# A change to a kernel

A Trainium2 kernel in raw Bass. Each change is traced through the code before it is run; then its result is given, and at the end why.

## The inputs

From the reference program:

~~~python
kernel_name = 'mk_adaln_d2_jaxref_r8_4f6504'
~~~

The reference program's inputs, by name, type and shape:

~~~text
L0_attn_x: float32 [1, 2048, 256]
L0_attn_wq: float32 [256, 256]
L0_attn_wk: float32 [256, 256]
L0_attn_wv: float32 [256, 256]
L0_attn_wo: float32 [256, 256]
L0_ffn_W: float32 [256, 256]
L0_ffn_bias: float32 [256]
L0_ffn_rw1: float32 [64, 256]
L0_ffn_rb1: float32 [64]
L0_ffn_rw2: float32 [32, 64]
L0_ffn_rb2: float32 [32]
L0_ffn_A: float32 [16, 16, 256]
L0_ffn_B: float32 [16, 256, 16]
L0_ffn_gates: float32 [16]
L0_c: float32 [1, 256]
L0_wmod: float32 [256, 1536]
L1_attn_slope_rate: float32 [16, 1, 1]
L1_attn_Wqkv: float32 [6144, 256]
L1_attn_Wg: float32 [2048, 256]
L1_attn_norm_w: float32 [2048]
L1_attn_Wo: float32 [256, 2048]
L1_ffn_W_up: float32 [1024, 256]
L1_ffn_W_gate: float32 [1024, 256]
L1_ffn_W_down: float32 [256, 1024]
L1_c: float32 [1, 256]
L1_wmod: float32 [256, 1536]
~~~

## The kernel

This version passes the check below. Parts that the changes do not touch are left out, as marked.

~~~python
from contextlib import ExitStack
import concourse.bass as bass
from concourse import mybir
F32 = mybir.dt.float32
F32R = mybir.dt.float32r
BF16 = mybir.dt.bfloat16
U32 = mybir.dt.uint32
ALU = mybir.AluOpType
ACT = mybir.ActivationFunctionType
AX = mybir.AxisListType
P = 128
S = 2048
D = 256
KD = D // P
TILES = S // P
GT = 4
GROUPS = TILES // GT
GN = GT * P
# ... lines 19 to 63 left out
class Norm:
    def __init__(self, nc, ctx, name, ident, eps, banks, before=0):
# ... lines 66 to 71 left out
        self.ident, self.eps, self.banks = ident, eps, banks
# ... lines 73 to 93 left out
    def tensor(self, nc, pe, sem):
        pe.wait_ge(sem["ln_xn"], self.nth)
        for k in range(KD):
            for t in range(GT):
                last = nc.tensor.transpose(self.banks[k][:, t * P:(t + 1) * P],
                                           self.xn[:, t, k * P:(k + 1) * P], self.ident[:])
# ... lines 100 to 121 left out
def modulation(nc, bank, x, ident, eps, mods, gates, ins):
    with ExitStack() as c:
# ... lines 124 to 132 left out
        sem = Stage(nc, c, "mod", "c", "wm0", "wm1", "ident", "x", "silu", "rep", "row", "signed", "abs", "vec")
        gate_at = ((1, 0), (2, D))
        own_at = ((0, 0, 4), (1, D, 2), (2, 0, 2))
        with nc.Block() as block:
            @block.sync
            def _(sp):
                for l in range(2):
                    sp.dma_start(cT[:, l, :], ins[f"c{l}"]).then_inc(sem["c"], 16)
                for l in range(2):
                    sp.dma_start(wm[:, l], ins[f"wmod{l}"]).then_inc(sem[f"wm{l}"], 16)
                    if l == 0:
                        sp.dma_start(ident[:], ins["ident"]).then_inc(sem["ident"], 16)
# ... lines 145 to 167 left out
            def _(v):
# ... lines 169 to 176 left out
                v.wait_ge(sem["ident"], 16)
                for l in range(2):
                    done = 0
                    for b, at, blocks in own_at:
                        v.wait_ge(sem["row"], 3 * l + b + 1)
                        src = bank[3 * l + b][:, at:at + blocks * P].rearrange("p (n q) -> p n q", q=P)
                        chain.did(nc.vector.tensor_tensor(own[:, l, done:done + blocks, :], src,
                                                          ident[:].unsqueeze(1).to_broadcast([P, blocks, P]), ALU.mult))
# ... lines 185 to 197 left out
class Stacks:
    def __init__(self, nc, ctx, bank, dram):
        self.nc, self.bank, self.dram = nc, bank, dram
# ... lines 201 to 220 left out
        at = slice(g * GN, (g + 1) * GN)
# ... lines 222 to 228 left out
    def load(self, eng, side, g, j, done):
        at = slice(j * GN, (j + 1) * GN)
        dst = (self.q, self.k)[side]
        src = self.dram[side, g * HG:(g + 1) * HG, :, at].rearrange("(pair hh) r s -> hh r pair s", hh=2)
# ... lines 233 to 241 left out
def rope_front(nc, bank, x, v_all, stacks, ident, eps, mods, ins):
    with ExitStack() as c:
        sb = lambda n, s, dt=F32: c.enter_context(nc.sbuf_tensor(f"rf_{n}", s, dt))
        norm = Norm(nc, c, "rf", ident, eps, bank[0:2])
# ... lines 246 to 263 left out
        with nc.Block() as block:
# ... lines 265 to 285 left out
            def _(gp):
                chain = Chain(gp, sem["pool"])
                for hh in range(2):
                    chain.link(nc.gpsimd.memset(stacks.k[hh * 64 + 32:hh * 64 + 64].bitcast(F32), 1.0))
                chain.link(nc.gpsimd.memset(stacks.vg[:], 0.0))
                chain.link(nc.gpsimd.memset(stacks.vg[:, :, :, :, DK:DK + 1], 1.0))
                gp.wait_ge(sem["mask"], 32)
                chain.link(nc.gpsimd.tensor_copy(stacks.mask[:], mask_f[:]))
                nc.gpsimd.tensor_copy(stacks.idm[:], idm_f[:])
        sem.clear()
        def turn(g, first=False, last=False):
            with nc.Block() as block:
                @block.vector
                def _(v):
                    chain = Chain(v, sem["vec"])
                    if not first:
                        stacks.low_parts(v, g - 1)
                    for t in range(GT):
                        v.wait_ge(sem["qk"], t + 1)
                        chain.did(nc.vector.tensor_tensor(pairs(straight[:, t % 2, :]), pairs(bank[2 + t % 2][:]),
                                                          table(cos, g, t), ALU.mult))
                        chain.link(nc.vector.tensor_tensor(pairs(crossed[:, t % 2, :]),
                                                           pairs(bank[2 + t % 2][:])[:, :, :, ::-1],
                                                           table(sin, g, t), ALU.mult))
                        nc.vector.tensor_tensor(turned[:, t, :], straight[:, t % 2, :], crossed[:, t % 2, :],
                                                ALU.add).then_inc(sem["turned"], 1)
                        if t == 1 and not last:
                            norm.moments(nc, v, chain, sem, rows(g + 1))
                        if t == 2 and not last:
                            norm.normalize(nc, v, chain, sem, rows(g + 1))
                    if not last:
                        norm.modulate(nc, None, v, sem, hT, factor, shift)
                @block.scalar
                def _(a):
                    if not first:
                        stacks.high_parts(a, g - 1)
                    for i in range(GT // 2):
                        if i == 1 and not last:
                            norm.scalar_std(nc, a, sem)
                        a.wait_ge(sem["v"], i + 1)
                        nc.scalar.copy(v_all[:, bass.ds(g * GT + 2 * i, 2), :],
                                       bank[i][:].rearrange("p (t n) -> p t n", t=2)).then_inc(sem["vcopy"], 1)
                    if not last:
                        norm.modulate(nc, a, None, sem, hT, factor, shift)
                @block.tensor
                def _(pe):
                    def turn_tile(t):
                        pe.wait_ge(sem["turned"], t + 1)
                        for j in range(4):
                            nc.tensor.transpose(bank[4 + j][:, t * P:(t + 1) * P],
                                                turned[:, t, j * P:(j + 1) * P], ident[:])
                    for i in range(GT // 2):
                        for t in (2 * i, 2 * i + 1):
                            if i:
                                turn_tile(t - 2)
                            for k in range(KD):
                                mm = nc.tensor.matmul(bank[2 + t % 2][:], hT[:, k, t * P:(t + 1) * P], wqk[:, k, :],
                                                      start=(k == 0), stop=(k == KD - 1))
                            mm.then_inc(sem["qk"], 1)
                        for t in (2 * i, 2 * i + 1):
                            for k in range(KD):
                                mm = nc.tensor.matmul(bank[i][:, (t % 2) * D:(t % 2 + 1) * D],
                                                      hT[:, k, t * P:(t + 1) * P], wv[:, k, :],
                                                      start=(k == 0), stop=(k == KD - 1))
                        mm.then_inc(sem["v"], 1)
                        if i == 0 and not first:
                            pe.wait_ge(stacks.sem["parts"], 4 * g)
                    turn_tile(2)
                    if not last:
                        pe.wait_ge(sem["vcopy"], GT // 2)
                        norm.tensor(nc, pe, sem)
                    turn_tile(3)
                if not first:
                    @block.sync
                    def _(sp):
                        stacks.store_chunk(sp, g - 1)
                        if g >= 2:
                            stacks.load_chunk(sp, g - 2)
            sem.clear()
        turn(0, first=True)
        for g in range(1, GROUPS - 1):
            turn(g)
        turn(GROUPS - 1, last=True)
# ... lines 369 to 374 stand in the diff
    return [(t, p, pr, GN if p < cq else P * (t + 1))
            for t in range(GT) for p in range(cq + 1) for pr in range(HG // 2)]
class Plan:
    pair = staticmethod(lambda w: 0.012 + 0.437e-3 * w)
    reduce = staticmethod(lambda w: 0.085 + 1.016e-3 * w)
    exp = staticmethod(lambda w: 0.065 + 0.84e-3 * w)
    values = staticmethod(lambda w: 0.09 + 1.66e-3 * w)
    SWITCH, MASKS, SEEN, FREE, TURN, ROWS, CUT, LOAD = 0.1, 0.14, 0.2, 0.1, 0.5, 3.2, 1.0, 30.0
    def __init__(self, steps):
        self.steps = steps
# ... lines 385 to 391 stand in the diff
        self.banks, self.exps, self.av, self.exped = [0.0] * MB, [0.0] * SB, [0.0] * NB, []
        self.part, self.row, self.sum, self.group_done = {}, {}, {}, {}
    def width(self, b):
        s, kb = self.blocks[b]
        return GN - max(0, kb - GT * self.steps[s][1]) * P
    def bank_taken(self, until):
        self.banks = self.banks[1:] + [until + self.FREE]
    def starts(self):
        out = {}
        if self.m < len(self.maxima):
            g = self.steps[self.maxima[self.m][0]][0]
            if g < 2 or g - 2 in self.group_done:
                out["max"] = max(self.banks[1], self.group_done[g - 2] + self.LOAD if g >= 2 else 0.0)
        if self.shifted in self.part:
            out["shift"] = max(self.banks[0], self.part[self.shifted])
        if self.turned in self.sum:
            out["turn"] = max(self.banks[0], self.sum[self.turned])
        if self.e < 2 * len(self.blocks):
            b, half = divmod(self.e, 2)
            s, kb = self.blocks[b]
            if s in self.row and b < self.b + NB:
                out["exp"] = max(self.exps[1], 0.0 if kb or half else self.row[s])
        if self.b < self.e // 2:
            s, kb = self.blocks[self.b]
            if kb or self.summed >= s:
                out["values"] = max(self.exped[self.b] + (self.CUT if kb >= GT * self.steps[s][1] else 0.0),
                                    self.sum[s - 1] if s and not kb else 0.0)
        return {kind: max(at, self.pe) for kind, at in out.items()}
    def urgency(self, kind, at):
        if kind == "values":
            return (0.0, 1.0, 0.5, 0.0, -1.0)[self.e // 2 - self.b]
        return {"max": self.dve - at - 1.2, "exp": self.act - at - 0.8, "shift": -2.0, "turn": 1.0}[kind]
    def take(self, kind, at, again=0):
# ... lines 425 to 430 stand in the diff
            self.pe = at + (1 + again) * self.pair(piece[3]) + (self.MASKS if piece[1] == self.steps[s][1] else 0.0)
            for _ in range(2):
                self.dve = max(self.dve, self.pe + self.SEEN) + self.reduce(piece[3])
                self.bank_taken(self.dve)
            self.m += 1
            if self.m == len(self.maxima) or self.maxima[self.m][0] != s:
                self.dve += 0.2
                self.part[s] = self.dve + 0.9
        elif kind == "shift":
            self.order.append(("shift", self.shifted))
            self.pe = at + self.TURN
            self.act = max(self.act, self.pe + self.SEEN) + 0.55
            self.bank_taken(self.act)
            self.row[self.shifted] = self.act + self.ROWS
            self.shifted += 1
        elif kind == "turn":
            self.order.append(("turn", self.turned))
            self.pe = at + self.TURN
            self.dve = max(self.dve, self.pe + self.SEEN) + 0.65
            self.bank_taken(self.dve)
            self.turned += 1
        elif kind == "exp":
            b, half = divmod(self.e, 2)
            self.order.append(("exp", *self.blocks[b], half))
            self.pe = at + self.pair(self.width(b))
            if b >= NB:
                self.act = max(self.act, self.av[b - NB - self.b] + self.SEEN)
            for _ in range(2):
                self.act = max(self.act, self.pe + self.SEEN) + self.exp(self.width(b))
                self.exps = self.exps[1:] + [self.act + self.FREE]
            self.e += 1
            if half:
                self.exped.append(self.act + self.FREE)
        else:
            s, kb = self.blocks[self.b]
            w = self.width(self.b)
            if kb and w > HALF and not self.half:
                self.half = 1
                self.order.append(("values", s, kb, 0))
                self.pe = at + self.values(HALF)
                return
            self.order.append(("values", s, kb, 1))
            self.pe = at + self.values(w - HALF if self.half else w)
            self.half = 0
            self.av = self.av[1:] + [self.pe + 0.1]
            self.b += 1
            if self.b == len(self.blocks) or self.blocks[self.b][0] != s:
                if s == self.last_step[self.steps[s][0]]:
                    self.group_done[self.steps[s][0]] = self.pe
    def spare(self, at, starts):
# ... lines 481 to 486 stand in the diff
            self.order.append(("sums", s))
            self.act = max(self.act, self.av[-1] + self.SEEN) + 0.5
            self.sum[s] = self.act + self.SEEN
            self.summed += 1
def attention_order(steps):
    plan = Plan(steps)
    while plan.turned < len(steps):
        plan.take_sums()
        starts = plan.starts()
# ... lines 496 to 504 stand in the diff
        sb = lambda n, s, dt=F32: c.enter_context(nc.sbuf_tensor(f"ra_{n}", s, dt))
        qst, kst, vg, idm, mask = stacks.q, stacks.k, stacks.vg, stacks.idm, stacks.mask
        prob = sb("prob", [P, NB, HG, GN])
        sums = sb("sums", [P, 2, GN])
        pm = sb("pm", [P, 2, GT, HG, GROUPS])
        negm = sb("negm", [P, len(steps), GT, HG])
        mp = sb("mp", [P, len(steps), GT, HG, 2], F32R)
        srow = sb("srow", [2 * HG, 2, GN])
        rec = sb("rec", [P, 2, GT, HG])
        loads = [f"load{g}" for g in range(2, HGROUPS)]
        sem = Stage(nc, c, "ra", *loads, "vg", "cut", "pm", "red", "neg", "mp", "trm", "evac",
                    "rows0", "rows1", "sc", "exp", "av", "avs", "trn", "norm", "vec", "pool")
        PM, ST, AV = bank[0:MB], bank[MB:MB + SB], bank[7]
        first_piece = [sum(len(pieces(cq)) for _, cq in steps[:s]) for s in range(len(steps) + 1)]
        first_block = [sum(GT * (cq + 1) for _, cq in steps[:s]) for s in range(len(steps) + 1)]
        last_step = {gi: s for s, (gi, _) in enumerate(steps)}
        first_step = {gi: s for s, (gi, _) in reversed(list(enumerate(steps)))}
        freed = []
        counts = {"red": 0, "evac": 0, "norm": 0}
        for entry in order:
            if entry[0] in BANKS:
                by = {"max": "red", "shift": "evac", "turn": "norm"}[entry[0]]
                for _ in range(BANKS[entry[0]]):
                    counts[by] += 1
                    freed.append((by, counts[by]))
        def take_bank(pe, n):
            if n >= MB:
                by, count = freed[n - MB]
                pe.wait_ge(sem[by], count)
            return PM[n % MB]
        def next_loads():
            due, at = [], {}
            for n, entry in enumerate(order):
                if entry[0] == "values" and entry[3]:
                    s, kb = entry[1:3]
                    gi, cq = steps[s]
                    if s == last_step[gi] and kb == GT * (cq + 1) - 1 and gi + 2 < HGROUPS:
                        due += [(gi + 2, side, q, s) for q in range(GROUPS) for side in (1, 0)]
                    elif due:
                        at[n] = due.pop(0)
            return at
        with nc.Block() as block:
            @block.sync
            def _(sp):
                stacks.load_chunk(sp, GROUPS - 2)
                stacks.store_chunk(sp, GROUPS - 1)
                stacks.load_chunk(sp, GROUPS - 1)
                at_entry = next_loads()
                for n, entry in enumerate(order):
                    if entry[0] == "shift":
                        s = entry[1]
                        gi, cq = steps[s]
                        rows = sem[f"rows{s % 2}"]
                        sp.wait_ge(sem["evac"], s + 1)
                        if s >= 2:
                            sp.wait_ge(rows, 64 * (s // 2))
                        for h in range(HG):
                            to = (h % 2) * 64 + TERMS
                            sp.dma_start(qst[to:to + 2, gi % 2, h // 2, cq * GN:(cq + 1) * GN].bitcast(F32),
                                         srow[2 * h:2 * h + 2, s % 2, :]).then_inc(rows, 16)
                    if n in at_entry:
                        g, side, q, s = at_entry[n]
                        sp.wait_ge(sem["av"], first_block[s + 1])
                        stacks.load(sp, side, g, q, sem[f"load{g}"])
            @block.gpsimd
            def _(gp):
                chain = Chain(gp, sem["pool"])
                def take_values(g):
                    src = v_all[:, :, g * (HG * DK):(g + 1) * (HG * DK)]
                    nc.gpsimd.tensor_copy(vg[:, g % 2, :, :, 0:DK], src.rearrange("p t (h d) -> p t h d", h=HG))\
                      .then_inc(sem["vg"], 1)
                def maxima_parts(s):
                    gp.wait_ge(sem["neg"], s + 1)
                    m, to = negm[:, s], mp[:, s]
                    chain.link(nc.gpsimd.tensor_copy(to[:, :, :, 0], m))
                    nc.gpsimd.tensor_tensor(to[:, :, :, 1], m, to[:, :, :, 0].bitcast(F32),
                                            ALU.subtract).then_inc(sem["mp"], 1)
                take_values(0)
                take_values(1)
                n = 0
                for entry in order:
# ... lines 586 to 605 left out
            def _(v):
                chain = Chain(v, sem["vec"])
                stacks.low_parts(v, GROUPS - 1)
                def reduce_piece(s, piece, n, at, last):
# ... lines 610 to 612 left out
                    for hh in range(2):
                        v.wait_ge(sem["pm"], 2 * n + hh + 1)
                        nc.vector.tensor_reduce(pm[:, s % 2, t, 2 * pr + hh, p:p + 1], PM[(at + hh) % MB][:, 0:w], AX.X,
# ... lines 616 to 620 left out
                def normalize(s, at):
                    gi, cq = steps[s]
                    v.wait_ge(sem["trn"], s + 1)
                    tr = PM[at % MB].rearrange("p (t h w) -> p t h w", t=GT, h=HG)
# ... lines 625 to 627 left out
                    dst = attn[:, cq * GT:(cq + 1) * GT, gi * (HG * DK):(gi + 1) * (HG * DK)]
# ... lines 629 to 632 left out
                for entry in order:
# ... lines 634 to 641 left out
            def _(a):
                stacks.high_parts(a, GROUPS - 1)
                e = at = 0
                for entry in order:
                    if entry[0] == "shift":
# ... lines 647 to 650 left out
                        nc.scalar.copy(srow[:, s % 2, :], PM[at % MB][0:2 * HG, :]).then_inc(sem["evac"], 1)
# ... lines 652 to 662 left out
                    if entry[0] == "sums":
                        s = entry[1]
                        a.wait_ge(sem["av"], first_block[s + 1])
                        if s >= 2:
                            a.wait_ge(sem["trn"], s - 1)
                        nc.scalar.copy(sums[:, s % 2, :], AV[:]).then_inc(sem["avs"], 1)
                    at += BANKS.get(entry[0], 0)
            @block.tensor
            def _(pe):
                def score_piece(s, piece, again, at):
                    t, p, pr, w = piece
                    gi, cq = steps[s]
                    if piece == pieces(cq)[0]:
                        if gi >= 2 and s == first_step[gi]:
                            pe.wait_ge(sem[f"load{gi}"], GROUPS * CHUNK_LOADS)
                        for j in range(cq + 1):
                            if gi < 2:
                                pe.wait_ge(stacks.sem[f"g{gi}c{j}"], CHUNK_LOADS)
                    out = [take_bank(pe, at + hh) for hh in range(2)]
                    for n in range(again + 1):
                        for hh in range(2):
                            on = slice(hh * 64, hh * 64 + TERMS)
                            last = nc.tensor.matmul(out[hh][:, 0:w],
                                                    qst[on, gi % 2, pr, cq * GN + t * P:cq * GN + (t + 1) * P],
                                                    kst[on, gi % 2, pr, p * GN:p * GN + w], start=True,
                                                    stop=(p < cq or n < again))
                            if p < cq and n == again:
                                last.then_inc(sem["pm"], 1)
                    if p == cq:
                        for j in range(2):
                            for hh in range(2):
                                on = slice(hh * 64, hh * 64 + 64)
                                last = nc.tensor.matmul(out[hh][:, w - P:w], idm[on, j, :], mask[on, j, :],
                                                        start=False, stop=(j == 1))
                                if j == 1:
                                    last.then_inc(sem["pm"], 1)
                def turn_maxima(s, at):
                    pe.wait_ge(sem["mp"], s + 1)
                    out = take_bank(pe, at)
                    for t in range(GT):
                        last = nc.tensor.transpose(out[0:2 * HG, t * P:(t + 1) * P],
                                                   mp[:, s, t].rearrange("p h w -> p (h w)").bitcast(F32), ident[:])
                    last.then_inc(sem["trm"], 1)
                def scores(s, kb, pr, e):
                    gi, cq = steps[s]
                    off = max(0, kb - GT * cq) * P
                    if kb == 0 and pr == 0:
                        pe.wait_ge(sem[f"rows{s % 2}"], 64 * (s // 2 + 1))
                    for hh in range(2):
                        if e + hh >= SB:
                            pe.wait_ge(sem["exp"], e + hh - SB + 1)
                        elif e + hh == 0:
                            pe.wait_ge(stacks.sem["parts"], 4 * GROUPS)
                        on = slice(hh * 64, hh * 64 + TERMS + 2)
                        nc.tensor.matmul(ST[(e + hh) % SB][:, off:GN], kst[on, gi % 2, pr, kb * P:(kb + 1) * P],
                                         qst[on, gi % 2, pr, cq * GN + off:(cq + 1) * GN],
                                         start=True, stop=True).then_inc(sem["sc"], 1)
                def values(s, kb, half):
                    gi, cq = steps[s]
                    off = max(0, kb - GT * cq) * P
                    first = off + HALF if kb and GN - off > HALF else off
                    on = slice(off, first) if half == 0 else slice(first, GN)
                    b = first_block[s] + kb
                    pe.wait_ge(sem["exp"], HG * (b + 1))
                    if kb >= GT * cq:
                        pe.wait_ge(sem["cut"], GT * s + kb - GT * cq + 1)
                    if kb == 0:
                        pe.wait_ge(sem["vg"], gi + 1)
                    if kb == 0 and s:
                        pe.wait_ge(sem["avs"], s)
                    for h in range(HG):
                        last = nc.tensor.matmul(AV[h * VW:(h + 1) * VW, on], vg[:, gi % 2, kb, h, :],
                                                prob[:, b % NB, h, on], start=(kb == 0),
                                                stop=(kb == GT * (cq + 1) - 1), skip_group_check=True)
                    if half:
                        last.then_inc(sem["av"], 1)
                def turn_sums(s, at):
                    pe.wait_ge(sem["avs"], s + 1)
                    out = take_bank(pe, at)
                    for t in range(GT):
# ... lines 743 to 748 stand in the diff
                        score_piece(*entry[1:], at)
                    if entry[0] == "shift":
                        turn_maxima(entry[1], at)
                    if entry[0] == "exp":
                        scores(entry[1], entry[2], entry[3], e)
                        e += 2
                    if entry[0] == "values":
                        values(*entry[1:])
                    if entry[0] == "turn":
                        turn_sums(entry[1], at)
                    at += BANKS.get(entry[0], 0)
        sem.clear()
def routed_ffn(nc, bank, x, attn, ident, eps, mods, gates, ins):
    with ExitStack() as c:
        sb = lambda n, s, dt=F32: c.enter_context(nc.sbuf_tensor(f"ff_{n}", s, dt))
        norm = Norm(nc, c, "ff", ident, eps, bank[0:2])
        hT = sb("hT", [P, KD, GN])
        stage = sb("stage", [P, GT, D])
        aT = sb("aT", [P, KD, GN])
        wo = sb("wo", [P, KD, D])
        wbase = sb("wbase", [P, KD, 2 * D])
        wexp = sb("wexp", [P, KD, D])
        rw1 = sb("rw1", [P, KD, RHID])
        rw2 = sb("rw2", [RHID, EXPERTS])
        rb1 = sb("rb1", [RHID, 1])
        vrows = sb("rows", [1, 2, EXPERTS])
        brow = sb("brow", [1, EXPERTS])
        bias = sb("bias", [1, D])
        gbias = sb("gbias", [P, D])
        res = sb("res", [P, GT, D])
        ones = sb("ones", [1, P])
        iota = sb("iota", [P, EXPERTS])
        sig = sb("sig", [RHID, GN])
        r1 = sb("r1", [RHID, GN])
        logit = sb("logit", [P, GT, EXPERTS])
        top = sb("top", [P, GT, 8])
        topi = sb("topi", [P, GT, 8], U32)
        topf = sb("topf", [P, GT, 2])
        gap = sb("gap", [P, 2, GT])
        sm = sb("sm", [P, 2, GT])
        coef = sb("coef", [P, 2, GT, EXPERTS])
        wxa = sb("wxa", [P, GT, D])
        wxaT = sb("wxaT", [P, KD, GN])
        upd = sb("upd", [P, GT, D])
        sem = Stage(nc, c, "ff", *LN_SEMS, "wo", "load", "stage", "atr", "aT", "y", "h1", "sig", "r1", "logit",
                    "gap", "sm", "base", "wxa", "wtr", "wxaT", "res", "ones", "bias")
        loads = (("wbase", wbase), ("wexp", wexp), ("rw1", rw1), ("rw2", rw2), ("rb1", rb1),
                 ("rows", vrows), ("bias", bias), ("iota", iota))
        rows = lambda g: x[:, bass.ds(g * GT, GT), :]
        two = lambda ap: ap.rearrange("p (t n) -> p t n", t=2)
        def take_attention(a, g):
            nc.scalar.copy(stage[:], attn[:, bass.ds(g * GT, GT), :]).then_inc(sem["stage"], 1)
        def turn_attention(pe):
            pe.wait_ge(sem["stage"], 1)
            for k in range(KD):
                for t in range(GT):
                    last = nc.tensor.transpose(bank[k][:, t * P:(t + 1) * P],
                                               stage[:, t, k * P:(k + 1) * P], ident[:])
                last.then_inc(sem["atr"], 1)
        def copy_attention(a):
            for k in range(KD):
                a.wait_ge(sem["atr"], k + 1)
                nc.scalar.copy(aT[:, k, :], bank[k][:]).then_inc(sem["aT"], 1)
        def project_out(pe):
            pe.wait_ge(sem["aT"], KD)
            for t in range(GT):
                for k in range(KD):
                    last = nc.tensor.matmul(bank[t // 2][:, (t % 2) * D:(t % 2 + 1) * D],
                                            aT[:, k, t * P:(t + 1) * P], wo[:, k, :],
                                            start=(k == 0), stop=(k == KD - 1))
                if t % 2:
                    last.then_inc(sem["y"], 1)
        def add_attention(v, chain, g):
            for i in range(GT // 2):
                v.wait_ge(sem["y"], i + 1)
                chain.did(nc.vector.tensor_tensor(upd[:, 2 * i:2 * i + 2, :], two(bank[i][:]),
                                                  gates[:, 0, 0:1, :].to_broadcast([P, 2, D]), ALU.mult))
            chain.settle()
            chain.link(nc.vector.tensor_tensor(rows(g), rows(g), upd[:], ALU.add))
            norm.moments(nc, v, chain, sem, rows(g))
# ... lines 829 to 871 left out
        def turn(g, first=False, last=False):
            with nc.Block() as block:
# ... lines 874 to 891 left out
                def _(pe):
# ... lines 893 to 917 left out
                    for k in range(KD):
                        for t in range(GT):
                            mm = nc.tensor.transpose(bank[2 + k][:, t * P:(t + 1) * P],
                                                     wxa[:, t, k * P:(k + 1) * P], ident[:])
# ... lines 922 to 981 left out
def decay_front(nc, bank, x, hT, first, ident, eps, mods, x_dram, ins):
    with ExitStack() as c:
        norms = [Norm(nc, c, f"df{g}", ident, eps, bank[2 * g:2 * g + 2], before=g) for g in range(GROUPS)]
# ... lines 985 to 1034 left out
def decay_attention(nc, bank, x, hT, first, ident, gates, x_dram, ins):
    with ExitStack() as c:
# ... lines 1037 to 1071 left out
        def split_weights(kind, a=None, gp=None, ve=None):
            at = columns[kind]
            if a is not None:
                nc.scalar.copy(w[0][:, :, at], raw[:, :, at]).then_inc(sem["wh"], 1)
            if gp is not None:
                gp.wait_ge(sem["wh"], list(columns).index(kind) + 1)
                nc.gpsimd.tensor_tensor(w[1][:, :, at], raw[:, :, at], w[0][:, :, at].bitcast(F32),
                                        ALU.subtract)
            if ve is not None:
                ve.wait_ge(sem["wh"], list(columns).index(kind) + 1)
# ... lines 1082 to 1087 left out
        def load_pair(sp, pair, done):
            sp.dma_start(raw[:], ins["wpair"][bass.ds(pair, 1)].rearrange("o p k n -> (o p) k n")).then_inc(done, 16)
        with nc.Block() as block:
# ... lines 1091 to 1099 left out
            def _(a):
                for kind in columns:
                    split_weights(kind, a=a)
# ... lines 1103 to 1109 left out
        def wide(kind, h):
            return [(kind, h, j) for j in range(GROUPS)]
# ... lines 1112 to 1131 left out
        with nc.Fori(0, PAIRS) as pr:
            with nc.Block() as block:
# ... lines 1134 to 1140 left out
                def _(a):
# ... lines 1142 to 1148 left out
                    def drain(some):
                        for item in some:
                            kind, h, j = item
# ... lines 1152 to 1158 left out
                            if kind == "g" and n >= 2:
# ... lines 1160 to 1162 left out
                            if kind == "v":
                                dst = v[:, j:j + 2, :].rearrange("p t n -> p (t n)")
                            else:
                                at = slice(j * GN, (j + 1) * GN)
                                dst = {"q": qT[:, at], "k": kT[:, at], "g": gT[:, n % 2, :]}[kind]
                            f, scale = (ACT.Tanh, 0.5) if kind == "g" else (ACT.Silu, 1.0)
# ... lines 1169 to 1204 left out
                def _(pe):
                    def project(item):
                        kind, h, j = item
# ... lines 1208 to 1211 left out
                        if kind == "v":
# ... lines 1213 to 1217 left out
                        else:
                            at = (column[kind] + h) * D1
# ... lines 1220 to 1223 left out
                    def turn_keys(h, j):
# ... lines 1225 to 1230 left out
                        for t in range(GT):
                            b = j * GT + t
                            last = nc.tensor.transpose(KTR[:, t * P:(t + 1) * P], kT[:, b * P:(b + 1) * P], ident[:])
# ... lines 1234 to 1446 left out
def ternary_ffn(nc, bank, x, ident, eps, mods, gates, ins, out):
    with ExitStack() as c:
        sb = lambda n, s, dt=F32: c.enter_context(nc.sbuf_tensor(f"tf_{n}", s, dt))
        norm = Norm(nc, c, "tf", ident, eps, bank[0:2])
# ... lines 1451 to 1464 left out
        sem = Stage(nc, c, "tf", *LN_SEMS, "load", "load2", "load3", "abs", "ones", "sum", "half", "wd", "up", "gate", "silu",
# ... lines 1466 to 1476 left out
        with nc.Block() as block:
# ... lines 1478 to 1493 left out
            def _(v):
# ... lines 1495 to 1499 left out
                for i in range(3):
                    one = slice(i, i + 1)
                    v.wait_ge(sem["sum"], i + 1)
# ... lines 1503 to 1511 left out
            def _(pe):
                norm.tensor(nc, pe, sem)
                pe.wait_ge(sem["ones"], 1)
                for i in range(3):
                    pe.wait_ge(sem["abs"], i + 1)
                    nc.tensor.matmul(bank[2 + i][:, 0:1], ones[:], asum[:, i:i + 1], start=True, stop=True)\
                      .then_inc(sem["sum"], 1)
# ... lines 1519 to 1564 left out
                                                      start=(e == 0 and p == 0), stop=(e == KE - 1 and p == 1))
                @block.scalar
                def _(a):
                    for e in range(KE + 1):
                        if e < KE:
                            a.wait_ge(sem["up"], e + 1)
                            if e >= 2:
                                a.wait_ge(sem["hid"], e - 1)
                            nc.scalar.activation(act[:, e % 2, :], bank[2 + e % 2][:], ACT.Silu,
                                                 scale=scale[:, 0:1]).then_inc(sem["silu"], 1)
                        if e:
                            a.wait_ge(sem["hid"], e)
                            nc.scalar.copy(hids[0][:, e - 1, :], hid[:, (e - 1) % 2, :]).then_inc(sem["hidh"], 1)
                    if not last:
                        norm.scalar_std(nc, a, sem)
                        norm.modulate(nc, a, None, sem, h, factor, shift)
                        norm.split(nc, a, None, sem, h, *parts(g + 1))
                @block.gpsimd
                def _(gp):
                    for e in range(KE):
                        gp.wait_ge(sem["hidh"], e + 1)
                        nc.gpsimd.tensor_tensor(hids[1][:, e, :], hid[:, e % 2, :], hids[0][:, e, :].bitcast(F32),
                                                ALU.subtract).then_inc(sem["hidl"], 1)
                @block.vector
                def _(v):
                    chain = Chain(v, sem["vec"])
                    for e in range(KE):
                        v.wait_ge(sem["silu"], e + 1)
                        v.wait_ge(sem["gate"], e + 1)
                        if e >= 2:
                            v.wait_ge(sem["hidl"], e - 1)
                        nc.vector.scalar_tensor_tensor(hid[:, e % 2, :], bank[4 + e % 2][:], scale[:, 1:2],
                                                       act[:, e % 2, :], ALU.mult, ALU.mult).then_inc(sem["hid"], 1)
                        if e in (1, 3) and not first:
                            finish(v, chain, g - 1, (e // 2,))
                        if e == 5 and not last:
                            norm.moments(nc, v, chain, sem, rows(g + 1))
                        if e == 3 and first:
                            round_weights(v, 2).then_inc(sem["wd"], 1)
                    if not last:
                        norm.normalize(nc, v, chain, sem, rows(g + 1))
                        norm.modulate(nc, None, v, sem, h, factor, shift)
                        norm.split(nc, None, v, sem, h, *parts(g + 1))
                if not first:
                    @block.sync
                    def _(sp):
                        store(sp, g - 1)
            sem.clear()
        turn(0, first=True)
        with nc.Fori(1, GROUPS - 1) as g:
            turn(g)
        turn(GROUPS - 1, last=True)
        with nc.Block() as block:
            @block.vector
            def _(v):
                finish(v, Chain(v, sem["vec"]), GROUPS - 1)
            @block.sync
            def _(sp):
                store(sp, GROUPS - 1)
        sem.clear()
class Banks:
    def __init__(self, whole):
        self.whole = whole
        self.each = [whole[:, i, :] for i in range(8)]
    def __getitem__(self, i):
        return self.each[i]
def build(nc, ins, out, keep=99):
    parts_dram = nc.dram_tensor("qk_parts", [2, H0, TERMS, S], F32, kind="Internal").ap()
    x_dram = nc.dram_tensor("x_saved", [P, TILES, D], F32, kind="Internal").ap()
    with ExitStack() as ctx:
        sb = lambda n, s, dt=F32: ctx.enter_context(nc.sbuf_tensor(n, s, dt))
        bank = Banks(ctx.enter_context(nc.psum_tensor("psum", [P, 8, 512], F32)))
        x = sb("x", [P, TILES, D])
        ident = sb("ident", [P, P])
        eps = sb("eps", [P, 1])
        mods = sb("mods", [P, 2, 2, 2, KD])
        gates = sb("gates", [P, 2, 2, D])
        modulation(nc, bank, x, ident, eps, mods, gates, ins)
        with ExitStack() as c0:
            attn = c0.enter_context(nc.sbuf_tensor("attn", [P, TILES, D], F32))
# ... lines 1645 to 1651 stand in the diff
            with ExitStack() as c1:
                one = lambda n, s: c1.enter_context(nc.sbuf_tensor(f"first_{n}", s, F32))
                first = (one("raw", [P, KD, 8 * D1]),
                         one("nw", [P, H1]), one("slope", [P, H1]),
                         one("steps", [P, 4, P]))
                decay_front(nc, bank, x, (high, low), first, ident, eps, mods, x_dram, ins)
                decay_attention(nc, bank, x, (high, low), first, ident, gates, x_dram, ins)
        ternary_ffn(nc, bank, x, ident, eps, mods, gates, ins, out)
def lay_out(i, np):
    kp = lambda a: np.ascontiguousarray(a.reshape(-1, P, a.shape[-1]).transpose(1, 0, 2))
    o = {}
    o["x"] = i["L0_attn_x"].reshape(TILES, P, D).transpose(1, 0, 2)
    o["ident"] = np.eye(P, dtype=np.float32)
    for l in range(2):
        o[f"c{l}"] = i[f"L{l}_c"].reshape(KD, P).T
        o[f"wmod{l}"] = kp(i[f"L{l}_wmod"])
    o["wqk"] = kp(np.concatenate([i["L0_attn_wq"].T, i["L0_attn_wk"].T], axis=1))
    o["wv"] = kp(i["L0_attn_wv"].T)
    pos = np.arange(S, dtype=np.float32)[:, None]
    inv = np.float32(10000.0) ** (-(np.arange(0, DK, 2, dtype=np.float32) / np.float32(DK)))
    ang = (pos * inv.astype(np.float32)).astype(np.float32)
    cos, sin = np.cos(ang), np.sin(ang)
    cos = np.stack([cos, cos], -1).reshape(TILES, P, DK)
    sin = np.stack([-sin, sin], -1).reshape(TILES, P, DK)
    o["cos"] = cos.transpose(1, 0, 2).astype(np.float32)
    o["sin"] = sin.transpose(1, 0, 2).astype(np.float32)
    r = np.arange(P)
    later = r[None, :] > r[:, None]
    both = lambda a: np.tile(a.reshape(2, P // 2, P).transpose(1, 0, 2), (2, 1, 1))
    o["mask"] = both(np.where(later, np.float32(-1e30), np.float32(0)))
    o["halves"] = both(np.eye(P, dtype=np.float32))
    o["wo"] = kp(i["L0_attn_wo"].T)
    a = i["L0_ffn_A"].reshape(D, D)
    o["wbase"] = kp(np.concatenate([i["L0_ffn_W"].T, a.T], axis=1))
    o["wexp"] = kp(i["L0_ffn_B"].transpose(0, 2, 1).reshape(D, D))
    o["rw1"] = kp(i["L0_ffn_rw1"].T)
    o["rw2"] = i["L0_ffn_rw2"][:EXPERTS].T
    o["rb1"] = i["L0_ffn_rb1"].reshape(RHID, 1)
    o["rows"] = np.stack([i["L0_ffn_rb2"][:EXPERTS], i["L0_ffn_gates"]]).reshape(1, 2, EXPERTS)
    o["bias"] = i["L0_ffn_bias"].reshape(1, D)
    o["iota"] = np.tile(np.arange(EXPERTS, dtype=np.float32), (P, 1))
    w = i["L1_attn_Wqkv"].reshape(PAIRS, 2, 3, D1, D)
    wg = i["L1_attn_Wg"].reshape(PAIRS, 2, D1, D)
    each = np.stack([w[:, 0, 0], w[:, 1, 0], w[:, 0, 1], w[:, 1, 1], wg[:, 0], wg[:, 1], w[:, 0, 2], w[:, 1, 2]], 1)
    each = each.reshape(PAIRS, 8 * D1, KD, P)
    o["wpair"] = each.transpose(0, 3, 2, 1)
    o["wo1"] = i["L1_attn_Wo"].reshape(D, PAIRS, 2, D1).transpose(1, 3, 2, 0)
    o["nw"] = i["L1_attn_norm_w"].reshape(H1, D1).T
    o["slope"] = np.tile(i["L1_attn_slope_rate"].reshape(1, H1), (P, 1))
    m, n = r[None, :], r[:, None]
    last = np.zeros((P, P), np.float32)
    last[:, 0] = P
    last[:, 1] = P - 1 - r
    o["steps"] = np.stack([np.maximum(m - n, 0), m >= n, np.broadcast_to(m + 1, (P, P)), last], 1).astype(np.float32)
    o["wup"] = kp(i["L1_ffn_W_up"].T).reshape(P, KD * DE)
    o["wgate"] = kp(i["L1_ffn_W_gate"].T).reshape(P, KD * DE)
    o["wdown"] = kp(i["L1_ffn_W_down"].T).reshape(P, KE * D)
    return {k: np.ascontiguousarray(a) for k, a in o.items()}
def kernel(**inputs):
    import numpy as np
    import concourse.bacc as bacc
    from concourse.bass_utils import run_bass_kernel_spmd
    arrays = lay_out({k: np.asarray(a) for k, a in inputs.items()}, np)
    nc = bacc.Bacc("TRN2", target_bir_lowering=False, num_devices=1)
    ins = {k: nc.dram_tensor(f"in_{k}", a.shape, mybir.dt.from_np(a.dtype), kind="ExternalInput").ap()
           for k, a in arrays.items()}
    out = nc.dram_tensor("out", [P, TILES, D], F32, kind="ExternalOutput").ap()
    build(nc, ins, out)
    r = run_bass_kernel_spmd(nc, [{f"in_{k}": a for k, a in arrays.items()}], core_ids=[0])
    return r.results[0]["out"].transpose(1, 0, 2).reshape(1, S, D)
~~~

## The check

Each version is built for the chip and then run in the instruction-level simulator with its race detector on. The run must end, and the outputs must be finite and agree with the reference within bounds. A version can fail by a data race, a semaphore race, a deadlock, NaN or inf, wrong values, a read of memory that it has not written, or a refusal by the build. The simulator fills memory that was never written with NaN and refuses most reads of bytes that still belong to an earlier tile.

## Change 1, to the kernel above

~~~diff
--- before.py
+++ after.py
@@ -369,6 +369,8 @@
 NB = 4
 MB, SB = 4, 3
 HALF = GN // 2
+WINDOW, DENSE = 3.4, 0.8
+WARM = 4
 BANKS = {"max": 2, "shift": 1, "turn": 1}
 STEPS = [(g, cq) for g in range(HGROUPS) for cq in (range(GROUPS) if g < HGROUPS - 1 else (3, 2, 1, 0))]
 def pieces(cq):
@@ -385,7 +387,7 @@
         self.blocks = [(s, kb) for s, (_, cq) in enumerate(steps) for kb in range(GT * (cq + 1))]
         self.maxima = [(s, piece) for s, (_, cq) in enumerate(steps) for piece in pieces(cq)]
         self.last_step = {g: s for s, (g, _) in enumerate(steps)}
-        self.order = []
+        self.order, self.streams = [], []
         self.pe = self.dve = self.act = 0.0
         self.paired = False
         self.m = self.e = self.b = self.half = self.shifted = self.summed = self.turned = 0
@@ -425,6 +427,10 @@
         if kind in ("max", "exp") and not self.paired:
             at += self.SWITCH
         self.paired = kind in ("max", "exp")
+        begun = at
+        self.give(kind, at, again)
+        self.streams = self.streams[-20:] + [(begun, self.pe)]
+    def give(self, kind, at, again):
         if kind == "max":
             s, piece = self.maxima[self.m]
             self.order.append(("max", s, piece, again))
@@ -481,6 +487,11 @@
         length = self.pair(self.maxima[self.m][1][3])
         until = min([self.dve - 0.5] + [t for kind, t in starts.items() if kind != "max"])
         return max(0, min(4, int((until - at - length) / length)))
+    def lacking(self, at):
+        length = self.pair(self.maxima[self.m][1][3])
+        since = at + length - WINDOW
+        dense = sum(b - max(a, since) for a, b in self.streams if b > since)
+        return max(0, min(2, round((DENSE * WINDOW - dense - length) / length))) if at > WINDOW else 0
     def take_sums(self):
         s = self.summed
         if s < len(self.steps) and self.turned > s - 2 and (self.b == len(self.blocks) or self.blocks[self.b][0] > s):
@@ -496,9 +507,9 @@
         soon = min(starts.values()) + 0.15
         at, kind = min(((at, kind) for kind, at in starts.items() if at <= soon),
                        key=lambda x: plan.urgency(x[1], x[0]))
-        plan.take(kind, at, plan.spare(at, starts) if kind == "max" else 0)
+        plan.take(kind, at, max(plan.spare(at, starts), plan.lacking(at)) if kind == "max" else 0)
     return plan.order
-def rope_attention(nc, bank, v_all, attn, ident, stacks):
+def rope_attention(nc, bank, x, v_all, attn, ident, stacks):
     steps = STEPS
     order = attention_order(steps)
     with ExitStack() as c:
@@ -743,6 +754,8 @@
                         last = nc.tensor.transpose(out[:, t * P:(t + 1) * P], sums[:, s % 2, t * P:(t + 1) * P],
                                                    ident[:])
                     last.then_inc(sem["trn"], 1)
+                for n in range(WARM):
+                    nc.tensor.matmul(PM[0][:], ident[:], x.rearrange("p t d -> p (t d)")[:, 0:GN], start=True, stop=True)
                 e = at = 0
                 for entry in order:
                     if entry[0] == "max":
@@ -1645,7 +1658,7 @@
             with nc.sbuf_tensor("v_all", [P, TILES, D], F32) as v_all, ExitStack() as c1:
                 stacks = Stacks(nc, c1, bank, parts_dram)
                 rope_front(nc, bank, x, v_all, stacks, ident, eps, mods, ins)
-                rope_attention(nc, bank, v_all, attn, ident, stacks)
+                rope_attention(nc, bank, x, v_all, attn, ident, stacks)
                 stacks.sem.clear()
             routed_ffn(nc, bank, x, attn, ident, eps, mods, gates, ins)
         with nc.sbuf_tensor("h1h", [P, KD, S], F32R) as high, nc.sbuf_tensor("h1l", [P, KD, S], F32R) as low:
~~~

### Trace

1. The diff, hunk by hunk.
   - New constants `WINDOW, DENSE = 3.4, 0.8` and `WARM = 4`.
   - `Plan` gains `self.streams`.
   - `take` keeps the switch cost and hands its body to `give`, then appends `(begun, self.pe)`.
   - New method `lacking` returns 0 to 2.
   - The driver passes `max(spare, lacking)` as `again` for "max" entries, so `order` may change.
   - `rope_attention` takes `x`, and the call site in `build` passes it.
   - The tensor queue starts with four matmuls into `PM[0]` (bank 0, 512 fp32) from `ident` and the first 512 columns of `x`. No semaphore changes.

2. Python of the split. `give(self, kind, at, again)` starts at `if kind == "max":` and uses only `self`, `kind`, `at` and `again`. The "values" branch has a bare `return` after the first half. It now leaves only `give`, so `take` still appends the stream. `self.streams = []` is set in `__init__` before use. `self.streams[-20:]` on an empty list is legal.

3. `lacking` values. It is evaluated only when the chosen kind is "max", which `starts` offers only while `self.m < len(self.maxima)`, so the index is valid. For a piece of w=128, `pair` = 0.012+0.056 = 0.068. With an idle window, (2.72-0-0.068)/0.068 is about 39, capped to 2. For w=512, `pair` = 0.236 and (2.72-0.236)/0.236 is about 10.5, again 2. With dense = 2.7 the value is negative, giving 0. For at <= 3.4 it is 0. `round` of a float gives an int, so `range(again + 1)` works. The maximum of the two stays at or below 4, the old cap.

4. Do more repeats alter a result or a count? In `score_piece` with p < cq and again=2, each `hh` gets three matmuls with `start=True, stop=True`, and `then_inc(sem["pm"], 1)` sits only on `n == again`. That makes two increments per piece, as `2 * n + hh + 1` on the vector side expects. With p == cq, n=0 and 1 close their groups. n=2 has stop=False and is followed by two mask matmuls with `start=False`, the second of which increments. The last `start=True` clears the written bits of that bank and overwrites, so nothing is summed twice. `hh` 0 and 1 go to different banks, so neither clears the other's bits. The PSUM page of the Trainium skill says a first matmul clears bits over its bank and quadrants and later ones accumulate; that matches this sequence. Counts and values hold.

5. Can a changed `order` deadlock PE against DVE, ACT or Pool? All queues walk the same list, so every wait must point backwards in it.
   - `take_bank` waits on `freed[n - MB]`, built from this same order and always an earlier entry.
   - "exp" needs `s in self.row`, set by an earlier "shift", and `b < self.b + NB`, so the probability slot's values entry is earlier.
   - "values" needs `self.b < self.e // 2` and `self.summed >= s` for kb 0.
   - "turn" needs `self.sum`, set by "sums".
   - "shift" needs `self.part`, set after the last piece of that step.
   
   These are conditions on membership. Times only choose among them. The printed waits therefore stay acyclic; the Pool loop body is left out.

6. The sync queue is the place where modelled time matters. `next_loads` issues one load per full "values" entry after a group ends: GROUPS=4 chunks times 2 sides is 8 loads. PE waits for `load{g}` at the first piece of group g, while sync also stops at each "shift" for `evac`. If that piece came before the eight entries with a shift in between, sync and PE could wait on each other. The plan withholds that piece until `group_done + LOAD`, 30 µs. A full block costs ACT four exps of 0.065+0.430 = 0.495, about 2.0 µs, and PE 0.472 for scores plus 0.94 for values. So about 15 full blocks fit in 30 µs.

7. Could the extra repeats starve values in those 30 µs? There are about two pieces per block (8(cq+1) pieces against 4(cq+1) blocks). Two extra repeats each add at most 4 x 0.236 = 0.94 µs of PE time per block. PE becomes 0.472 + 0.94 + 0.472 + 0.94 = 2.8 µs, and 30/2.8 is about 10 blocks, still above 8. This worst case also cannot persist, since `lacking` goes to zero as the 3.4 µs window fills to 80 percent. The margin is smaller but remains; diagonal blocks are narrower and quicker.

8. Warm matmul operands. `ident` is [128,128] F32 and `x` is [128,16,256] F32. Flattened to [128,4096] and cut to 512 columns, it is contiguous. The output is [128,512] fp32, 2 KiB, exactly one bank. Both operands are F32, as in the passing `hT` by `wqk` product. Is `.rearrange` legal on `x` without `[:]`? The other printed uses act on access patterns, but the programming model shows the call directly on a tensor. That leaves a small residual doubt about the builder.

9. Who writes `x` and `ident` first? `modulation` loads `ident`, waited on with `sem["ident"]`. `x` has its own semaphore there, and `rope_front` already normalizes all four groups' rows of `x`, so rows 0 and 1 of the tile axis have landed. Inside the attention block no printed line writes `x`; `attn`, `qst`, `vg` and `prob` are other tensors. The four reads see finite, settled data.

10. Who else touches bank 0 at that moment? The block opens with `low_parts` on DVE and `high_parts` on ACT for group 3. Their bodies are left out, but the transposes they consume are written to `bank[4 + j]`, banks 4 to 7. The last front-end users of bank 0 are the value matmuls and the ACT copy under `vcopy`, in the preceding Block. The old first piece also wrote `PM[0]` with only chunk load waits ahead of it, and chunk 0 was queued back in turn 2. The new write is earlier in time but under the same block boundary.

11. Warm matmuls against the first piece. Four writes of bank 0 are followed by the step 0 piece with w=128 in `PM[0]`, also on PE. The Trainium skill's TensorE page states that matmuls start and complete in program order and that a single increment on the last one is sound. DVE's first read waits `pm >= 1`, on the later matmul, and covers only 0:w, which that matmul overwrote. Columns 128 to 511 hold finite leftovers of `x` that no reader of width w touches. `at` starts at 0 after the warm loop, so the bank numbering is unshifted and no `freed` count moves.

12. Weighing. No certain fault appears. The riskiest new access is the unguarded write to bank 0; it is closed by the front's Block end, by the parts living in banks 4 to 7, and by `then_inc(sem["pm"], 1)` on the later matmul. Next comes the reshuffled order with the 30 µs load margin, then the bare `x.rearrange`. The forecast is that the version passes.

Verdict before the run: it passes the check (chance of passing: 88 in 100).

### Result

The version passed the check. It also gave the right result on a Trainium2 chip.

## Why change 1 passed

A near version failed with a data race:

~~~text
PsumBankConflict: PSUM bank conflict (core 0): Activation READ(psum) and the earlier PE WRITE(psum) both use PSUM bank 7, partitions 0-31, and nothing orders them: the earlier instruction is PE instruction #176 and engine Activation is only synchronized with PE instructions through #172.
Prior Instruction I-4157 :  PE Matmult out=[dt.float32@psum_set+3584:[[4096, 128], [1, 512]]] in=[dt.float32@x_set:[[4096, 128], [1, 512]], dt.float32@ident_set:[[128, 128], [1, 128]]] start_tensor_calc=True stop_tensor_calc=True tile_size=(128, 128) tile_position=(0, 0) 
[cut]
~~~

From that version to this one:

~~~diff
--- before.py
+++ after.py
@@ -756,5 +756,5 @@
                     last.then_inc(sem["trn"], 1)
                 for n in range(WARM):
-                    nc.tensor.matmul(AV[:], ident[:], x.rearrange("p t d -> p (t d)")[:, 0:GN], start=True, stop=True)
+                    nc.tensor.matmul(PM[0][:], ident[:], x.rearrange("p t d -> p (t d)")[:, 0:GN], start=True, stop=True)
                 e = at = 0
                 for entry in order:
~~~

The risky point is which bank the four warm matmuls write. They stand at the head of the tensor queue with no wait, while ACT opens the same Block with `stacks.high_parts(a, GROUPS - 1)` and DVE with `low_parts`. The bodies are left out, but the front's transposes went to `bank[4 + j]`, banks 4 to 7. The message confirms an Activation read of bank 7.

PE waits for the end of these reads at `pe.wait_ge(stacks.sem["parts"], 4 * GROUPS)`, ahead of the first write to `ST`. The near version wrote `AV`, which is `bank[7]`, before that wait: PE #176, while Activation was synchronized only through #172.

This version writes `PM[0]`, bank 0. The last printed users of that bank are the front's value matmuls and the ACT copy, in an earlier Block. The next writer is the first score piece, on PE as well; DVE reads only after that piece's `pm` increment. The deciding rule, stated by the message and by the Trainium skill's PSUM page, is that two engines' accesses to one bank in the same partitions need an order, reads included.

The trace in hindsight. The forecast was right. Step 10 decided it: it put the parts in banks 4 to 7 and bank 0's last users in the preceding Block. It rested on left-out bodies; the near run's message confirms the bank 7 read.

Step 6 is false in "0.94 for values": with kb above 0 a full block is split at `HALF`, so it costs 2 x (0.09 + 0.425) = 1.03. Step 7 repeats it, so its "2.8 µs" is 2.91 µs; 30/2.91 is still about 10 blocks, above 8.

Step 11 is false in "which that matmul overwrote": the first piece has p == cq, so its `pm` increment sits on the second mask matmul, which adds with `start=False`. The overwrite of 0:w is done by the last score matmul with `start=True`, earlier on PE, so the conclusion stands.

Step 9 rests on left-out lines: rows 0 and 1 of `x` belong to group 0, whose normalization is not printed. The pass settles that doubt, the `x.rearrange` doubt of step 8 and the order doubts of steps 5 to 7.

To carry over. When dummy matmuls are added at the head of a tensor queue, list which PSUM banks the other engines still read at the start of that Block, and check that the target bank is none of them or that a wait on those reads stands ahead.
